# Pacing of the final chunk's slot-table scatter DMAs on the GpSimd queue in stage A

A Trainium2 kernel in raw Bass, reviewed for correctness before it was run.

## The reference

~~~python
import numpy as np
import jax
import jax.numpy as jnp
def _softmax(x, axis=-1):
    return jax.nn.softmax(x, axis=axis)
def _gelu(x):
    return jax.nn.gelu(x, approximate=True)
def _silu(x):
    return jax.nn.silu(x)
def _sigmoid(x):
    return jax.nn.sigmoid(x)
def _layernorm(x, axis=-1, eps=1e-05):
    m = jnp.mean(x, axis=axis, keepdims=True)
    v = jnp.var(x, axis=axis, keepdims=True)
    return (x - m) / jnp.sqrt(v + eps)
def _scatter_add(tgt, idx, src, axis=0):
    return tgt.at[idx].add(src)
def _segment_sum(src, seg, n):
    return jax.ops.segment_sum(src, seg, n)
kernel_name = 'mk_prb_d1_jaxref_r4_622d3a'
def setup_inputs(seed: int=0):
    np.random.seed(seed)
    _w = jnp.asarray
    def _L0_attn_setup():
        import jax, jax.numpy as jnp
        import numpy as np
        N_HEAD = 16
        N_KV = 4
        N_EMBD = 512
        HEAD_DIM = N_EMBD // N_HEAD
        GROUP = N_HEAD // N_KV
        key = jax.random.key(seed)
        ks = jax.random.split(key, 5)
        B, S = (2, 512)
        scale = 0.02
        return {'x': jax.random.normal(ks[0], (B, S, N_EMBD), dtype=jnp.float32), 'Wq': jax.random.normal(ks[1], (N_EMBD, N_EMBD), dtype=jnp.float32) * scale, 'Wk': jax.random.normal(ks[2], (N_EMBD, N_EMBD // GROUP), dtype=jnp.float32) * scale, 'Wv': jax.random.normal(ks[3], (N_EMBD, N_EMBD // GROUP), dtype=jnp.float32) * scale, 'Wo': jax.random.normal(ks[4], (N_EMBD, N_EMBD), dtype=jnp.float32) * scale}
    _L0_attn_in = _L0_attn_setup()
    def _L0_ffn_setup():
        import jax, jax.numpy as jnp
        import numpy as np
        B, S, H = (1, 256, 512)
        I = 352
        E = 32
        K = 6
        G = 8
        TG = 3
        NSH = 2
        SCALE = 16.0
        C = 96
        def _moe_forward(x3, gate_w, w_gate_up, w_down, ws_gate_up, ws_down):
            b, s, h = x3.shape
            x = x3.reshape(-1, h)
            T = x.shape[0]
            logits = x @ gate_w.T
            grouped = logits.reshape(T, G, E // G)
            group_scores = jnp.max(grouped, axis=-1)
            _, group_idx = jax.lax.top_k(group_scores, TG)
            group_keep = jnp.zeros((T, G), bool).at[jnp.arange(T)[:, None], group_idx].set(True)
            masked = jnp.where(group_keep[..., None], grouped, 0.0)
            scores = masked.reshape(T, E)
            probs = jax.nn.softmax(scores.astype(jnp.float32), axis=-1)
            topk_w, topk_idx = jax.lax.top_k(probs, K)
            topk_w = topk_w * SCALE
            flat_e = topk_idx.reshape(-1)
            tok_idx = jnp.repeat(jnp.arange(T), K)
            oh = jax.nn.one_hot(flat_e, E, dtype=jnp.int32)
            pos = jnp.take_along_axis(jnp.cumsum(oh, axis=0) - 1, flat_e[:, None], axis=1)[:, 0]
            valid = pos < C
            slot = jnp.where(valid, flat_e * C + pos, E * C)
            buf = jnp.zeros((E * C + 1, h), x.dtype).at[slot].set(x[tok_idx])
            xb = buf[:E * C].reshape(E, C, h)
            gu = jnp.einsum('ech,ehf->ecf', xb, w_gate_up)
            g, u = jnp.split(gu, 2, axis=-1)
            act = jax.nn.silu(g) * u
            yb = jnp.einsum('eci,eih->ech', act, w_down)
            yflat = jnp.concatenate([yb.reshape(E * C, h), jnp.zeros((1, h), yb.dtype)], axis=0)
            y_pairs = yflat[slot].reshape(T, K, h)
            out = jnp.einsum('tk,tkh->th', topk_w.astype(x.dtype), y_pairs)
            gu_s = x @ ws_gate_up
            gs, us = jnp.split(gu_s, 2, axis=-1)
            out = out + jax.nn.silu(gs) * us @ ws_down
            return out.reshape(b, s, h)
        key = jax.random.key(seed)
        ks = jax.random.split(key, 6)
        s = 0.02
        return {'hidden_states': jax.random.normal(ks[0], (B, S, H), jnp.float32), 'gate_w': jax.random.normal(ks[1], (E, H), jnp.float32) * s, 'w_gate_up': jax.random.normal(ks[2], (E, H, 2 * I), jnp.float32) * s, 'w_down': jax.random.normal(ks[3], (E, I, H), jnp.float32) * s, 'ws_gate_up': jax.random.normal(ks[4], (H, 2 * I * NSH), jnp.float32) * s, 'ws_down': jax.random.normal(ks[5], (I * NSH, H), jnp.float32) * s}
    _L0_ffn_in = _L0_ffn_setup()
    _d = {'L0_attn_x': _L0_attn_in['x'], 'L0_attn_Wq': _L0_attn_in['Wq'], 'L0_attn_Wk': _L0_attn_in['Wk'], 'L0_attn_Wv': _L0_attn_in['Wv'], 'L0_attn_Wo': _L0_attn_in['Wo'], 'L0_ffn_gate_w': _L0_ffn_in['gate_w'], 'L0_ffn_w_gate_up': _L0_ffn_in['w_gate_up'], 'L0_ffn_w_down': _L0_ffn_in['w_down'], 'L0_ffn_ws_gate_up': _L0_ffn_in['ws_gate_up'], 'L0_ffn_ws_down': _L0_ffn_in['ws_down']}
    _x0 = _d['L0_attn_x']
    _d['L0_attn_x'] = jax.random.normal(jax.random.fold_in(jax.random.key(seed), 1), (4, 2048, 512), dtype=_x0.dtype)
    del _x0
    return _d
def reference(L0_attn_x, L0_attn_Wq, L0_attn_Wk, L0_attn_Wv, L0_attn_Wo, L0_ffn_gate_w, L0_ffn_w_gate_up, L0_ffn_w_down, L0_ffn_ws_gate_up, L0_ffn_ws_down):
    def _L0_attn_ref(x, Wq, Wk, Wv, Wo):
        import jax, jax.numpy as jnp
        import numpy as np
        N_HEAD = 16
        N_KV = 4
        N_EMBD = 512
        HEAD_DIM = N_EMBD // N_HEAD
        GROUP = N_HEAD // N_KV
        B, S, _ = x.shape
        scale = HEAD_DIM ** (-0.5)
        q = (x @ Wq).reshape(B, S, N_KV, GROUP, HEAD_DIM)
        k = (x @ Wk).reshape(B, S, N_KV, HEAD_DIM)
        v = (x @ Wv).reshape(B, S, N_KV, HEAD_DIM)
        scores = jnp.einsum('bqkgd,bskd->bkgqs', q, k) * scale
        causal = jnp.triu(jnp.ones((S, S), dtype=bool), k=1)
        scores = jnp.where(causal, jnp.finfo(scores.dtype).min, scores)
        attn = jax.nn.softmax(scores, axis=-1)
        out = jnp.einsum('bkgqs,bskd->bqkgd', attn, v)
        out = out.reshape(B, S, N_EMBD)
        return out @ Wo
    def _L0_ffn_ref(hidden_states, gate_w, w_gate_up, w_down, ws_gate_up, ws_down):
        import jax, jax.numpy as jnp
        import numpy as np
        B, S, H = (1, 256, 512)
        I = 352
        E = 32
        K = 6
        G = 8
        TG = 3
        NSH = 2
        SCALE = 16.0
        C = 96
        def _moe_forward(x3, gate_w, w_gate_up, w_down, ws_gate_up, ws_down):
            b, s, h = x3.shape
            x = x3.reshape(-1, h)
            T = x.shape[0]
            logits = x @ gate_w.T
            grouped = logits.reshape(T, G, E // G)
            group_scores = jnp.max(grouped, axis=-1)
            _, group_idx = jax.lax.top_k(group_scores, TG)
            group_keep = jnp.zeros((T, G), bool).at[jnp.arange(T)[:, None], group_idx].set(True)
            masked = jnp.where(group_keep[..., None], grouped, 0.0)
            scores = masked.reshape(T, E)
            probs = jax.nn.softmax(scores.astype(jnp.float32), axis=-1)
            topk_w, topk_idx = jax.lax.top_k(probs, K)
            topk_w = topk_w * SCALE
            flat_e = topk_idx.reshape(-1)
            tok_idx = jnp.repeat(jnp.arange(T), K)
            oh = jax.nn.one_hot(flat_e, E, dtype=jnp.int32)
            pos = jnp.take_along_axis(jnp.cumsum(oh, axis=0) - 1, flat_e[:, None], axis=1)[:, 0]
            valid = pos < C
            slot = jnp.where(valid, flat_e * C + pos, E * C)
            buf = jnp.zeros((E * C + 1, h), x.dtype).at[slot].set(x[tok_idx])
            xb = buf[:E * C].reshape(E, C, h)
            gu = jnp.einsum('ech,ehf->ecf', xb, w_gate_up)
            g, u = jnp.split(gu, 2, axis=-1)
            act = jax.nn.silu(g) * u
            yb = jnp.einsum('eci,eih->ech', act, w_down)
            yflat = jnp.concatenate([yb.reshape(E * C, h), jnp.zeros((1, h), yb.dtype)], axis=0)
            y_pairs = yflat[slot].reshape(T, K, h)
            out = jnp.einsum('tk,tkh->th', topk_w.astype(x.dtype), y_pairs)
            gu_s = x @ ws_gate_up
            gs, us = jnp.split(gu_s, 2, axis=-1)
            out = out + jax.nn.silu(gs) * us @ ws_down
            return out.reshape(b, s, h)
        return _moe_forward(hidden_states, gate_w, w_gate_up, w_down, ws_gate_up, ws_down)
    x = L0_attn_x
    xn = _layernorm(x, axis=-1)
    x = x + _L0_attn_ref(xn, L0_attn_Wq, L0_attn_Wk, L0_attn_Wv, L0_attn_Wo) + _L0_ffn_ref(xn, L0_ffn_gate_w, L0_ffn_w_gate_up, L0_ffn_w_down, L0_ffn_ws_gate_up, L0_ffn_ws_down)
    return x
_drawn_inputs = setup_inputs
def setup_inputs(seed=0):
    import zlib
    import numpy as np
    out = dict(_drawn_inputs(seed))
    spreads = {}
    factors = {'L0_attn_Wq': 8.0,
     'L0_attn_Wk': 8.0,
     'L0_attn_Wv': 4.237,
     'L0_attn_Wo': 4.354,
     'L0_ffn_gate_w': 5.536,
     'L0_ffn_w_gate_up': 4.155,
     'L0_ffn_w_down': 4.193,
     'L0_ffn_ws_gate_up': 3.367,
     'L0_ffn_ws_down': 3.372}
    for name, (base, spread) in spreads.items():
        noise = np.random.default_rng([zlib.crc32(name.encode()), seed]).standard_normal(out[name].shape)
        drawn = base * np.exp(spread * noise) if base else spread * noise
        out[name] = jnp.asarray(drawn.astype(out[name].dtype))
    for name, factor in factors.items():
        out[name] = (out[name] * factor).astype(out[name].dtype)
    return out
~~~

## The kernel before

This version passed the check below.

Parts that the change does not touch are left out, as marked.

~~~python
from collections import deque
from contextlib import ExitStack
import concourse.bass as bass
from concourse import mybir
ALU = mybir.AluOpType
ACT = mybir.ActivationFunctionType
AX = mybir.AxisListType
F32 = mybir.dt.float32
F32R = mybir.dt.float32r
BF16 = mybir.dt.bfloat16
U32 = mybir.dt.uint32
ds = bass.ds
P = 128
B, S, D = 4, 2048, 512
T = B * S
NH, NKV, HD = 16, 4, 32
GROUP = NH // NKV
KC = D // P
CH = 512
NT = CH // P
NC = T // CH
JC = S // CH
SCALE = HD ** -0.5
EPS = 1e-5
E, TOPK, NG, TG, CAP, I = 32, 6, 8, 3, 96, 352
GE = E // NG
ROUTE_SCALE = 16.0
ISH = 2 * I
FM = (ISH + P - 1) // P
FT = ISH - (FM - 1) * P
NOSLOT = 100000.0
IC = (I + P - 1) // P
IT = I - (IC - 1) * P
NKT = S // P
BG = B * NKV
NEG = -1.0e30
LOWEST = -3.0e38
C_Q, C_K, C_V, C_GU = 0, D, D + P, D + 2 * P
WCOL = C_GU + 2 * ISH
R3 = 3 * HD
R = 3
MROW = GROUP * NKT
NQ = 4
WEXP = KC * 2 * I
WDN = (I + P - 1) // P * D
def carried(nc, ctx):
    def sb(name, shape, dt=F32):
        return ctx.enter_context(nc.sbuf_tensor(name, shape, dt))
    def sem(name):
        return ctx.enter_context(nc.semaphore(name))
# ... lines 51 to 111 left out
def stage_a(nc, t, car):
    ctx = ExitStack()
    with ctx:
        def sb(name, shape, dt=F32):
            return ctx.enter_context(nc.sbuf_tensor(name, shape, dt))
        def ps(name, shape):
            return ctx.enter_context(nc.psum_tensor(name, shape, F32))
        def sem(name):
            return ctx.enter_context(nc.semaphore(name))
# ... lines 121 to 142 left out
        lg = sb("lg", [P, NT, E])
        gm = sb("gm", [P, NT, NG])
        gt = sb("gt", [P, NT, NG, NG])
        eq = sb("eq", [P, NT, NG, NG])
        rank = sb("rank", [P, NT, NG])
        keep = sb("keep", [P, NT, NG])
        sc = sb("sc", [P, NT, E])
        rmax = sb("rmax", [P, NT])
        shf = sb("shf", [P, NT, E])
        pe_ = sb("pexp", [P, NT, E])
        rs = sb("rs", [P, NT])
        rr = sb("rr", [P, NT])
        prob = sb("prob", [P, NT, E])
        v8 = sb("v8", [P, NT, 8])
        i8 = sb("i8", [P, NT, 8], U32)
        i8f = sb("i8f", [P, NT, 8])
        oh = sb("oh", [P, NT, TOPK, E])
        mask = sb("mask", [P, NT, E], BF16)
        cnt = sb("cnt", [P, E])
        pos = sb("pos", [P, NT, E])
        ovf = sb("ovf", [P, NT, E])
        slt = sb("slt", [P, NT, E])
        ohs = sb("ohs", [P, NT, TOPK, E])
        slk = sb("slk", [P, NT, TOPK])
        slot = sb("slot", [P, NT, TOPK], U32)
        pay = sb("pay", [P, NT, TOPK, 2], U32)
        tokf = sb("tokf", [P, NT])
        empty = sb("empty", [CAP, E, 2], U32)
        ACCB = 3
        acc = ps("acc", [P, ACCB, CH])
        xtp = ps("xtp", [P, 2, CH])
        yp = ps("yp", [P, 2, D])
        smp = ps("smp", [P, CH])
        cst_in = sem("cst_in")
        w_in = [sem(f"w_in{n}") for n in range(2 * NT)]
        g_in = sem("g_in")
        g_hi_done = sem("g_hi_done")
        g_lo_done = sem("g_lo_done")
        w_hi_done = sem("w_hi_done")
        w_lo_done = sem("w_lo_done")
        init_v = sem("init_v")
        x_in = sem("x_in")
        x_first = [sem(f"x_first{i}") for i in range(NT)]
        xr_in = sem("xr_in")
        xn_out = sem("xn_out")
        qkv_out = sem("qkv_out")
        y_out = car["base_out"]
        tab_out = sem("tab_out")
        tab_init = sem("tab_init")
        acc_done = sem("acc_done")
        xt_done = sem("xt_done")
        vt_psum = sem("vt_psum")
        lt_psum = sem("lt_psum")
        pos_psum = sem("pos_psum")
        y_done = sem("y_done")
        qhi_done = sem("qhi_done")
        qlo_done = sem("qlo_done")
        v_done = sem("v_done")
        l_done = sem("l_done")
        vt_done = sem("vt_done")
        lt_read = sem("lt_read")
        pos_read = sem("pos_read")
        shf_done = sem("shf_done")
        pexp_done = sem("pexp_done")
        mask_done = sem("mask_done")
        slots_done = sem("slots_done")
        ln_done = sem("ln_done")
        x_free = sem("x_free")
        sil_done = sem("sil_done")
        glu_done = sem("glu_done")
        hhi_done = sem("hhi_done")
        hlo_done = sem("hlo_done")
        xhi_done = sem("xhi_done")
        xlo_done = sem("xlo_done")
        ysb_done = sem("ysb_done")
        upt_done = sem("upt_done")
        var_done = sem("var_done")
        dev_done = sem("dev_done")
        rstd_done = sem("rstd_done")
        dve_pass, pe_pass, sp_pass, pool_pass = (sem(f"{e}_pass_a") for e in ("dve", "pe", "sp", "pool"))
        chain = sem("chain")
        NACC = NKV + 3 + 2 * FM - 1
        FIRST_F = NKV + 3
        blocks = [(C_K, 2 * P), (C_Q, D)]
        blocks += [(a, min(CH, WCOL - a)) for a in range(C_GU, WCOL, CH)]
        pieces = []
        for a, n in blocks:
            for k in range(KC):
                pieces.append((t["w_a"][k * P:(k + 1) * P, a:a + n], w_hi[:, k, a:a + n], w_lo[:, k, a:a + n], n))
        NEAR = 2 * KC
        def split_by(col):
            return KC * (1 + max(n for n, (a, w) in enumerate(blocks) if a <= col < a + w))
        for m in range(FM):
            pieces.append((t["w_d"][m * P:(m + 1) * P, :], d_hi[:, m, :], d_lo[:, m, :], D))
        NPC = len(pieces)
        stg = [y_sb[:, i, :] for i in range(NT)] + [v_f[:], sil[:], h_sb[:], v_t[:].rearrange("p t d -> p (t d)")]
        NST = len(stg)
        LATE = NPC - FM
        place = [n % NST for n in range(LATE)] + [0, 1, 2, 3, 5, 6]
        def staged(n):
            return stg[place[n]][:, 0:pieces[n][3]]
        def earlier(n):
            return [m for m in range(n) if place[m] == place[n]]
        iota_e = cst[:, 0:E]
        tri = cst[:, E:E + NG * NG].rearrange("p (a b) -> p a b", b=NG)
        tok0 = cst[:, E + NG * NG:]
        x_d = t["x"].rearrange("(c t p) d -> c p t d", p=P, t=NT)
        xn_d = t["xn"][0:T, :].rearrange("(c t p) d -> c p t d", p=P, t=NT)
        base_d = t["base"][0:T, :].rearrange("(c t p) d -> c p t d", p=P, t=NT)
        v_d = t["v"].rearrange("(c t p) d -> c p t d", p=P, t=NT)
        def chunk(ap, c):
            return ap[c] if isinstance(c, int) else ap[ds(c, 1)].rearrange("o p t d -> (o p) t d")
        def columns(ap4, c):
            if isinstance(c, int):
                return ap4[c // JC, :, :, (c % JC) * CH:(c % JC + 1) * CH].rearrange("g p s -> p g s")
            return ap4[ds(c // JC, 1), :, :, ds((c % JC) * CH, CH)].rearrange("o g p s -> (o p) g s")
        block = ctx.enter_context(nc.Block())
        @block.sync
        def _(sp):
            for i in range(NT):
                sp.dma_start(x_sb[:, i, :], x_d[0][:, i, :]).then_inc(x_first[i], 16)
            for n, (src, hi, lo, cols) in enumerate(pieces):
                if n == LATE:
                    sp.wait_ge(ln_done, NT)
                    sp.dma_start(x_sb[:], chunk(x_d, 1)).then_inc(x_in, 16)
                if earlier(n):
                    sp.wait_ge(w_lo_done, earlier(n)[-1] + 1)
                sp.dma_start(staged(n), src).then_inc(w_in[place[n]], 16)
            sp.dma_start(car["bias"][:, CH - P:CH], t["cmask"]).then_inc(car["bias_in"], 16)
            sp.dma_start(t["tab"].rearrange("(s e) w -> s e w", e=E), empty[:]).then_inc(tab_init, 16)
            sp.dma_start(chunk(xn_d, 0), xn[:]).then_inc(xn_out, 16)
            def body(c, nxt, nxt2):
                sp.wait_ge(ysb_done, c * NT + 2)
                sp.sem_inc(sp_pass, 1)
                sp.dma_start(y_sb[:], chunk(x_d, c)).then_inc(xr_in, 16)
                if not nxt:
                    sp.wait_ge(xn_out, 16 * NC)
                    sp.wait_ge(xt_done, NC * KC)
                    load_weights(sp, t, 0, car["wgu0"], car["wdn0"], car["w_in"][0])
                sp.wait_ge(qlo_done, c * (NKV + 1) + NKV + 1)
                sp.sem_inc(sp_pass, 1)
                sp.wait_ge(qhi_done, c * (NKV + 1) + NKV + 1)
                sp.sem_inc(sp_pass, 1)
                sp.dma_start(columns(t["q_hi"], c), qk_hi[:, 0:NKV, :].bitcast(F32)).then_inc(qkv_out, 16)
                sp.dma_start(columns(t["q_lo"], c), qk_lo[:, 0:NKV, :].bitcast(F32)).then_inc(qkv_out, 16)
                sp.dma_start(columns(t["k_hi"], c), qk_hi[:, NKV:NKV + 1, :].bitcast(F32)).then_inc(qkv_out, 16)
                sp.dma_start(columns(t["k_lo"], c), qk_lo[:, NKV:NKV + 1, :].bitcast(F32)).then_inc(qkv_out, 16)
                sp.wait_ge(vt_done, c + 1)
                sp.sem_inc(sp_pass, 1)
                sp.dma_start(chunk(v_d, c), v_t[:]).then_inc(qkv_out, 16)
                if nxt:
                    sp.wait_ge(ln_done, c * NT + 2 * NT)
                    sp.sem_inc(sp_pass, 1)
                    sp.dma_start(chunk(xn_d, c + 1), xn[:]).then_inc(xn_out, 16)
                if nxt2:
                    sp.dma_start(x_sb[:], chunk(x_d, c + 2)).then_inc(x_in, 16)
                if not nxt:
                    sp.wait_ge(acc_done, NC * NACC)
                    for part in range(JC // 2):
                        load_qk(sp, t, car, 0, 0, part)
                if nxt:
                    sp.wait_ge(ysb_done, c * NT + NT + 2)
                    sp.sem_inc(sp_pass, 1)
                    sp.dma_start(chunk(base_d, c), y_sb[:]).then_inc(y_out, 16)
                    sp.wait_ge(y_out, c * 16 + 16)
                    sp.sem_inc(sp_pass, 1)
            sp.wait_ge(w_lo_done, NPC)
            with sp.Fori(0, NC - 2) as c:
                body(c, True, True)
            body(NC - 2, True, False)
            body(NC - 1, False, False)
            sp.wait_ge(tab_init, 48)
            sp.wait_ge(xn_out, 16 * NC)
            sp.wait_ge(qkv_out, 80 * NC)
        @block.gpsimd
        def _(pool):
            pool.wait_ge(tab_init, 48)
            def store_entries(tiles):
                for i in tiles:
                    for k in range(TOPK):
                        nc.gpsimd.indirect_dma_start(
                            t["tab"], bass.IndirectOffsetOnAxis(ap=slot[:, i, k:k + 1], axis=0),
                            pay[:, i, k, :], None, bounds_check=E * CAP - 1, oob_is_err=False,
                        ).then_inc(tab_out, 16)
            with pool.Fori(0, NC - 1) as c:
                pool.wait_ge(slots_done, c + 1)
                pool.sem_inc(pool_pass, 1)
                store_entries([0])
                pool.wait_ge(y_done, c * NT + 1)
                pool.sem_inc(pool_pass, 1)
                store_entries([1])
                for i in (2, 3):
                    pool.wait_ge(acc_done, c * NACC + NACC + 3 * i - 5)
                    pool.sem_inc(pool_pass, 1)
                    store_entries([i])
                pool.wait_ge(tab_out, c * (16 * NT * TOPK) + 16 * NT * TOPK)
                pool.sem_inc(pool_pass, 1)
            pool.wait_ge(slots_done, NC)
            pool.sem_inc(pool_pass, 1)
            for i in range(NT):
                store_entries([i])
                if i < NT - 1:
                    pool.wait_ge(tab_out, 16 * TOPK * (NT * (NC - 1) + i + 1))
        @block.scalar
        def _(act):
            def deviation(c):
                act.wait_ge(var_done, 2 * c + 2)
                nc.scalar.activation(dev[:], var[:], ACT.Sqrt).then_inc(dev_done, 1)
            act.dma_start(cst[:], t["cst"]).then_inc(cst_in, 16)
            act.dma_start(uppf[:], t["upper"]).then_inc(cst_in, 16)
            act.dma_start(ident[:], t["ident"]).then_inc(cst_in, 16)
            act.dma_start(g_f[:], t["w_g"]).then_inc(g_in, 16)
            act.wait_ge(init_v, 4)
            act.dma_start(t["xn"][T:T + CAP, :], xn[0:CAP, 0, :]).then_inc(tab_init, 16)
            act.dma_start(t["base"][T:T + CAP, :], xn[0:CAP, 0, :]).then_inc(tab_init, 16)
            deviation(0)
            def whi(ns):
                for n in ns:
                    act.wait_ge(w_in[place[n]], 16 * (len(earlier(n)) + 1))
                    nc.scalar.activation(pieces[n][1], staged(n), ACT.Copy).then_inc(w_hi_done, 1)
            act.wait_ge(g_in, 16)
            nc.scalar.activation(gw[:, :, 0:E], g_f[:], ACT.Copy).then_inc(g_hi_done, 1)
            whi(range(KC))
            def xhi(c, ks=range(KC)):
                for k in ks:
                    act.wait_ge(xt_done, c * KC + k + 1)
                    nc.scalar.activation(x_hi[:, k, :], xtp[:, k % 2, :], ACT.Copy).then_inc(xhi_done, 1)
            def logits(c):
                act.wait_ge(acc_done, c * NACC + 1)
                nc.scalar.activation(l_f[:], acc[0:2 * E, 0, :], ACT.Copy).then_inc(l_done, 1)
            def body(c, nxt, begin=False):
                def high(i):
                    act.wait_ge(acc_done, c * NACC + i + 3)
                    nc.scalar.activation(qk_hi[:, i, :], acc[:, (i + 2) % ACCB, :], ACT.Copy).then_inc(qhi_done, 1)
                if not begin:
                    logits(c)
                act.wait_ge(acc_done, c * NACC + 2)
                nc.scalar.activation(v_f[:], acc[:, 1, :], ACT.Copy).then_inc(v_done, 1)
                act.wait_ge(qkv_out, c * 80)
                high(0)
                if begin:
                    whi(range(LATE, LATE + 2))
                high(1)
                if begin:
                    whi(range(LATE + 2, LATE + 4))
                act.wait_ge(vt_psum, c + 1)
                nc.scalar.activation(v_t[:].rearrange("p t d -> p (t d)"), smp[:], ACT.Copy).then_inc(vt_done, 1)
                high(2)
                if begin:
                    whi(range(LATE + 4, NPC))
                act.wait_ge(shf_done, c + 1)
                nc.scalar.activation(pe_[:], shf[:], ACT.Exp).then_inc(pexp_done, 1)
                high(3)
                high(4)
                if nxt:
                    deviation(c + 1)
                if begin:
                    act.wait_ge(w_lo_done, NPC)
                for m in range(FM):
                    last = m == FM - 1
                    rows = FT if last else P
                    i = FIRST_F + 2 * m
                    act.wait_ge(acc_done, c * NACC + i + 1)
                    act.wait_ge(glu_done, c * FM + m + FM)
                    nc.scalar.activation(sil[0:rows, :], acc[0:rows, i % ACCB, :], ACT.Silu).then_inc(sil_done, 1)
                    act.wait_ge(glu_done, c * FM + m + 1 + FM)
                    nc.scalar.activation(h_hi[0:rows, m, :], h_sb[0:rows, :], ACT.Copy).then_inc(hhi_done, 1)
                if nxt:
                    act.wait_ge(acc_done, c * NACC + NACC)
                    xhi(c + 1)
            act.wait_ge(init_v, 1)
            xhi(0, (0, 1))
            whi(range(KC, NEAR))
            xhi(0, (2, 3))
            whi(range(NEAR, NEAR + 2))
            logits(0)
            whi(range(NEAR + 2, LATE))
            act.wait_ge(w_lo_done, LATE)
            body(0, True, True)
            with act.Fori(0, NC - 2) as c:
                body(c + 1, True)
            body(NC - 1, False)
            act.wait_ge(tab_out, 16 * NT * TOPK * NC)
            act.dma_start(car["ids"], t["tab"].rearrange("(s e) w -> s e w", e=E)).then_inc(car["tok_in"], 16)
        @block.vector
        def _(dve):
            N_CHAIN = 20
            count = [0]
            def link(ins, c):
                count[0] += 1
                ins.then_inc(chain, 1)
                dve.wait_ge(chain, c * N_CHAIN + count[0])
            V = nc.vector
            V.memset(ones[:], float(E)).then_inc(init_v, 1)
            V.memset(cnt[:], 0.0).then_inc(init_v, 1)
            V.memset(empty[:], 0).then_inc(init_v, 1)
            V.memset(xn[:, 0, :], 0.0).then_inc(init_v, 1)
            dve.sem_inc(glu_done, FM)
            dve.sem_inc(ysb_done, 2)
            dve.wait_ge(cst_in, 48)
            V.tensor_scalar(before[:], uppf[:], float(E), None, ALU.mult).then_inc(init_v, 1)
            V.tensor_copy(tokf[:], tok0).then_inc(init_v, 1)
            dve.wait_ge(init_v, 4)
            V.tensor_scalar(empty[:, :, 0], tok0[0:CAP, 0:1].to_broadcast([CAP, E]), float(T), None,
                            ALU.add).then_inc(init_v, 1)
            dve.wait_ge(init_v, 7)
            def ln_stats(c, begin=False):
                if not begin:
                    dve.wait_ge(x_in, c * 16)
                for i in range(NT):
                    if begin:
                        dve.wait_ge(x_first[i], 16)
                    V.bn_stats(out=stats[:, i, :], in_=x_sb[:, i, :]).then_inc(x_free, 1)
            def ln_variance(c):
                dve.wait_ge(x_free, c * NT + NT)
                dve.sem_inc(dve_pass, 1)
                for i in range(NT):
                    last = V.bn_aggr(out=mv[:, i, :], in_=stats[:, i, :])
                last.then_inc(var_done, 1)
                dve.wait_ge(var_done, 2 * c + 1)
                V.tensor_scalar(var[:], mv[:, :, 1], EPS, None, ALU.add).then_inc(var_done, 1)
            def ln_inverse(c):
                dve.wait_ge(dev_done, c + 1)
                V.reciprocal(rstd[:], dev[:]).then_inc(rstd_done, 1)
                dve.wait_ge(rstd_done, c * 5 + 1)
                V.tensor_tensor(nwt[:], var[:], rstd[:], ALU.mult).then_inc(rstd_done, 1)
                dve.wait_ge(rstd_done, c * 5 + 2)
                V.tensor_tensor(nwt[:], nwt[:], rstd[:], ALU.mult).then_inc(rstd_done, 1)
                dve.wait_ge(rstd_done, c * 5 + 3)
                V.tensor_scalar(nwt[:], nwt[:], -0.5, 1.5, ALU.mult, ALU.add).then_inc(rstd_done, 1)
                dve.wait_ge(rstd_done, c * 5 + 4)
                V.tensor_tensor(rstd[:], rstd[:], nwt[:], ALU.mult).then_inc(rstd_done, 1)
            def ln_scale(c):
                dve.wait_ge(rstd_done, c * 5 + 5)
                dve.wait_ge(tab_init, 32)
                dve.wait_ge(xn_out, c * 16)
                dve.wait_ge(xt_done, c * KC)
                for i in range(NT):
                    V.tensor_scalar(xn[:, i, :], x_sb[:, i, :], mv[:, i, 0:1], rstd[:, i:i + 1],
                                    ALU.subtract, ALU.mult).then_inc(ln_done, 1)
            def xlo(c, ks=range(KC)):
                for k in ks:
                    dve.wait_ge(xhi_done, c * KC + k + 1)
                    V.tensor_tensor(x_lo[:, k, :], xtp[:, k % 2, :], x_hi[:, k, :].bitcast(F32),
                                    ALU.subtract).then_inc(xlo_done, 1)
            ln_stats(0, True)
            ln_variance(0)
            ln_inverse(0)
            ln_scale(0)
            def wlo(ns):
                for n in ns:
                    dve.wait_ge(w_hi_done, n + 1)
                    V.tensor_tensor(pieces[n][2], staged(n), pieces[n][1].bitcast(F32),
                                    ALU.subtract).then_inc(w_lo_done, 1)
            dve.wait_ge(g_hi_done, 1)
            V.tensor_tensor(gw[:, :, E:2 * E], g_f[:], gw[:, :, 0:E].bitcast(F32), ALU.subtract).then_inc(g_lo_done, 1)
            xlo(0, (0, 1))
            wlo(range(KC))
            xlo(0, (2, 3))
            wlo(range(KC, LATE))
            def body(c, nxt, begin=False):
                count[0] = 0
                def low(i):
                    dve.wait_ge(qhi_done, c * (NKV + 1) + i + 1)
                    V.tensor_tensor(qk_lo[:, i, :], acc[:, (i + 2) % ACCB, :], qk_hi[:, i, :].bitcast(F32),
                                    ALU.subtract).then_inc(qlo_done, 1)
                dve.wait_ge(lt_psum, c + 1)
                V.tensor_reduce(lg[:], smp[:, 0:2 * NT * E].rearrange("p (t h e) -> p t e h", h=2, e=E), AX.X,
                                ALU.add).then_inc(lt_read, 1)
                dve.wait_ge(lt_read, c + 1)
                link(V.tensor_reduce(gm[:].rearrange("p t g -> p (t g)"),
                                     lg[:].rearrange("p t (g e) -> p (t g) e", g=NG), AX.X, ALU.max), c)
                other = gm[:].unsqueeze(2).to_broadcast([P, NT, NG, NG])
                own = gm[:].unsqueeze(3).to_broadcast([P, NT, NG, NG])
                V.tensor_tensor(gt[:], other, own, ALU.is_gt)
                link(V.tensor_tensor(eq[:], other, own, ALU.is_equal), c)
                link(V.tensor_tensor(eq[:], eq[:], tri.unsqueeze(1).to_broadcast([P, NT, NG, NG]), ALU.mult), c)
                link(V.tensor_tensor(gt[:], gt[:], eq[:], ALU.add), c)
                link(V.tensor_reduce(rank[:].rearrange("p t g -> p (t g)"),
                                     gt[:].rearrange("p t a b -> p (t a) b"), AX.X, ALU.add), c)
                low(0)
                link(V.tensor_scalar(keep[:], rank[:], float(TG), None, ALU.is_lt), c)
                link(V.tensor_tensor(sc[:].rearrange("p t (g e) -> p t g e", g=NG),
                                     lg[:].rearrange("p t (g e) -> p t g e", g=NG),
                                     keep[:].unsqueeze(3).to_broadcast([P, NT, NG, GE]), ALU.mult), c)
                link(V.tensor_reduce(rmax[:], sc[:], AX.X, ALU.max), c)
                V.tensor_tensor(shf[:], sc[:], rmax[:].unsqueeze(2).to_broadcast([P, NT, E]),
                                ALU.subtract).then_inc(shf_done, 1)
                if begin:
                    wlo(range(LATE, LATE + 2))
                low(1)
                if nxt:
                    ln_stats(c + 1)
                    ln_variance(c + 1)
                if begin:
                    wlo(range(LATE + 2, LATE + 4))
                low(2)
                if begin:
                    wlo(range(LATE + 4, NPC))
                dve.wait_ge(pexp_done, c + 1)
                link(V.tensor_reduce(rs[:], pe_[:], AX.X, ALU.add), c)
                link(V.reciprocal(rr[:], rs[:]), c)
                link(V.tensor_tensor(prob[:], pe_[:], rr[:].unsqueeze(2).to_broadcast([P, NT, E]), ALU.mult), c)
# ... lines 546 to 554 left out
                link(V.tensor_copy(i8f[:], i8[:]), c)
                link(V.tensor_tensor(oh[:], iota_e.unsqueeze(1).unsqueeze(1).to_broadcast([P, NT, TOPK, E]),
                                     i8f[:, :, 0:TOPK].unsqueeze(3).to_broadcast([P, NT, TOPK, E]),
                                     ALU.is_equal), c)
                with nc.allow_low_precision(reason="sums of zeros and at most one 1 are exact"):
# ... lines 560 to 589 left out
                def entries():
                    link(V.tensor_tensor(ohs[:], oh[:], slt[:].unsqueeze(2).to_broadcast([P, NT, TOPK, E]),
                                         ALU.mult), c)
                    link(V.tensor_reduce(slk[:], ohs[:], AX.X, ALU.add), c)
                    dve.wait_ge(tab_out, c * (16 * NT * TOPK))
                    V.tensor_copy(slot[:], slk[:])
                    V.tensor_copy(pay[:, :, :, 0], tokf[:].unsqueeze(2).to_broadcast([P, NT, TOPK]))
                    link(V.tensor_scalar(pay[:, :, :, 1].bitcast(F32), v8[:, :, 0:TOPK], ROUTE_SCALE, None,
                                         ALU.mult), c)
                    V.tensor_scalar(tokf[:], tokf[:], float(CH), None, ALU.add).then_inc(slots_done, 1)
# ... lines 600 to 618 left out
                if not nxt:
                    V.memset(car["mx"][:], LOWEST).then_inc(init_v, 1)
                    V.memset(car["bias"][:, 0:CH - P], 0.0).then_inc(init_v, 1)
                    dve.wait_ge(acc_done, NC * NACC)
                    for kst in car["kst"]:
                        V.memset(kst[R3:R3 + 1, :].bitcast(F32), 1.0).then_inc(init_v, 1)
# ... lines 625 to 634 left out
            body(0, True, True)
            with dve.Fori(0, NC - 2) as c:
                body(c + 1, True)
            body(NC - 1, False)
        @block.tensor
        def _(pe):
            M = nc.tensor.matmul
# ... lines 642 to 742 left out
            pe.wait_ge(init_v, 7)
            with pe.Fori(0, NC - 1) as c:
                body(c, True)
            body(NC - 1, False)
def maxima_pieces():
    pieces = []
# ... lines 749 to 761 left out
AHEAD = 20
PIECES_OF_PAIR = (7, 6, 7, 9, 8, 8, 7, 9, 8, 8, 12, 6, 8, 10, 8, 7, 9, 8, 8, 7)
# ... lines 764 to 777 left out
def negate_block(dve, att, mred, c):
    n = c % JC
    V = dve
# ... lines 781 to 797 left out
def carried_to_b(nc, ctx, car):
    def sb(name, shape, dt=F32):
        return ctx.enter_context(nc.sbuf_tensor(name, shape, dt))
    def sem(name):
        return ctx.enter_context(nc.semaphore(name))
# ... lines 803 to 816 left out
def stage_m(nc, t, car, att):
    ctx = ExitStack()
    with ctx:
        def sb(name, shape, dt=F32):
            return ctx.enter_context(nc.sbuf_tensor(name, shape, dt))
        def ps(name, shape):
            return ctx.enter_context(nc.psum_tensor(name, shape, F32))
        def sem(name):
            return ctx.enter_context(nc.semaphore(name))
# ... lines 826 to 852 left out
        NM = maxima_by_step()[AHEAD]
        ends = [n for n in block_ends() if n < NM]
        LAST = E - 2
        AHEAD_OF_ROWS = 10
# ... lines 857 to 880 left out
        def _(pool):
# ... lines 882 to 890 left out
            for n in range(NQ):
                gather(n)
            pool.wait_ge(car["base_out"], 16 * NC)
            for n in range(1, E - 1):
                if n + NQ - 1 < E:
# ... lines 896 to 926 left out
        def _(dve):
            V = nc.vector
# ... lines 929 to 963 left out
        def _(pe):
            M, TR = nc.tensor.matmul, nc.tensor.transpose
# ... lines 966 to 1026 left out
def stage_b(nc, t, car, att):
    ctx = ExitStack()
    with ctx:
        def sb(name, shape, dt=F32):
            return ctx.enter_context(nc.sbuf_tensor(name, shape, dt))
        def ps(name, shape):
            return ctx.enter_context(nc.psum_tensor(name, shape, F32))
        def sem(name):
            return ctx.enter_context(nc.semaphore(name))
        def two(name, shape, dt=F32):
            return [sb(f"{name}{p}", shape, dt) for p in range(2)]
        LAG = 2
        RP, HELD = 14, 7
# ... lines 1040 to 1044 left out
        EL = GROUP * CH // P
# ... lines 1046 to 1050 left out
        NB = 7
# ... lines 1052 to 1070 left out
        NK = len(steps)
        NU = GROUP * NK
        fours = [n for n, (j, kt, r) in enumerate(steps) if r < 0 and kt % 4 == 0]
        NF = len(fours)
        ADDS = 6
        END = BG - 1
# ... lines 1077 to 1081 left out
        INVERTED, SCALED = LAG + 5, LAG + 8
# ... lines 1083 to 1096 left out
        NM = len(pieces)
# ... lines 1098 to 1217 left out
        def _(pool):
# ... lines 1219 to 1222 left out
            def group(bg, prev):
                for k in range(NK):
# ... lines 1225 to 1239 left out
                    for gi, f in enumerate(fours):
                        G = bg * NF + gi
# ... lines 1242 to 1317 left out
        def _(dve):
            V = nc.vector
# ... lines 1320 to 1358 left out
        def _(pe):
            M, TR = nc.tensor.matmul, nc.tensor.transpose
# ... lines 1361 to 1455 left out
def stage_c(nc, t, car):
    ctx = ExitStack()
    with ctx:
        def sb(name, shape, dt=F32):
            return ctx.enter_context(nc.sbuf_tensor(name, shape, dt))
        def sem(name):
            return ctx.enter_context(nc.semaphore(name))
# ... lines 1463 to 1470 left out
        LAST = BG * JC - 1
        NQ = 4
        y = [sb(f"y_c{q}", [P, NT, D]) for q in range(NQ)]
        ops = ctx.enter_context(nc.psum_tensor("cps", [P, 8, D], F32))
# ... lines 1475 to 1497 left out
        def _(sp):
# ... lines 1499 to 1515 left out
            for q in range(NQ - 1):
                load_base(sp, q, q)
            with sp.Fori(0, NC // NQ - 1) as i:
                body(i, True)
            body(NC // NQ - 1, False)
        @block.gpsimd
        def _(pool):
# ... lines 1523 to 1525 left out
        def _(act):
# ... lines 1527 to 1541 left out
            body(0, False)
            with act.Fori(0, NC // NQ - 1) as i:
                body(i + 1)
            store(NC - 1, NQ - 1)
            for q in range(NQ):
                act.wait_ge(y_st[q], 16 * (NC // NQ) + (16 if q == NQ - 1 else 0))
        @block.vector
        def _(dve):
            V = nc.vector
# ... lines 1551 to 1566 left out
            for part in range(NT):
                cols = slice(part * P, (part + 1) * P)
                V.reciprocal(rden[LAST % 2][:, cols], den[LAST % 2][:, cols]).then_inc(rden_done, 1)
            with dve.Fori(0, NC // NQ - 2) as i:
                body(i + 1, True)
            body(NC // NQ - 1, False)
        @block.tensor
        def _(pe):
            pe.sem_inc(o_done, 2 * NT)
            pe.wait_ge(w_lo, KC)
            pe.wait_ge(car["lo_first"], KC)
            with pe.Fori(0, NC // 2) as i:
                for p in range(2):
                    c = 2 * i + p
# ... lines 1581 to 1589 left out
def host_constants(np):
    tri = np.tril(np.ones((NG, NG), np.float32), -1).reshape(-1)
    row = np.concatenate([np.arange(E), tri]).astype(np.float32)
    cst = np.concatenate([np.tile(row, (P, 1)), (np.arange(P)[:, None] + P * np.arange(NT)[None, :])], 1)
# ... lines 1594 to 1609 left out
def scratch(nc, out, dbg=()):
    def dram(name, shape, dt):
        return nc.dram_tensor(name, shape, dt, **({"kind": "ExternalOutput"} if name in dbg else {})).ap()
# ... lines 1613 to 1617 left out
def kernel(**inputs):
# ... lines 1619 to 1623 left out
    for name, a in {**host_layout(_np, inputs), **host_constants(_np)}.items():
        arrays[f"in_{name}"] = a
        t[name] = nc.dram_tensor(f"in_{name}", a.shape, mybir.dt.from_np(a.dtype), kind="ExternalInput").ap()
    t["out"] = nc.dram_tensor("out", [T, D], F32, kind="ExternalOutput").ap()
# ... lines 1628 to 1639 left out
~~~

## The change

The last chunk's routing entries are scattered into the slot table by 24 indirect DMAs, six for each of four token tiles. Earlier, the queue drained completely after each tile before the next was issued. The change lets two tiles be in flight, issuing tile `i` once tile `i - 2` is counted complete. This should hide DMA completion latency at the end of the stage while still bounding the number of outstanding DMAs.

~~~diff
--- before.py
+++ after.py
@@ -339,11 +339,11 @@
                 pool.sem_inc(pool_pass, 1)
             pool.wait_ge(slots_done, NC)
             pool.sem_inc(pool_pass, 1)
             for i in range(NT):
+                if i > 1:
+                    pool.wait_ge(tab_out, 16 * TOPK * (NT * (NC - 1) + i - 1))
                 store_entries([i])
-                if i < NT - 1:
-                    pool.wait_ge(tab_out, 16 * TOPK * (NT * (NC - 1) + i + 1))
         @block.scalar
         def _(act):
             def deviation(c):
                 act.wait_ge(var_done, 2 * c + 2)
~~~

## The check

The check is the build for the chip, then a run in the instruction-level simulator with its race detector on. The run must end, and the outputs must be finite and agree with the reference within bounds. The ways it can end:

A. it passes
B. a data race: two accesses to the same memory (SBUF, PSUM or DRAM) that nothing orders, a PSUM bank conflict among them
C. a semaphore race: a wait that different increments can meet, or an increment or clear that is not ordered with a wait and can change what the wait sees
D. deadlock or hang: instructions wait on each other for ever, whether the build finds the cycle, the simulator stops, or the run times out
E. NaN or inf turns up in an output or on the way
F. wrong values: finite, but they differ from the reference by more than the check allows
G. a read of memory that was never written or still holds another tile's data, or an access out of bounds
H. the build refuses the kernel: no space, an operand or instruction that the hardware rules do not allow, or a check of the builder such as low-precision accumulation
I. the chip stops the program with an error

## The review, before the run

**Scope.** Only the GpSimd tail after `pool.Fori(0, NC - 1)` changes. It touches the DRAM table `t["tab"]`, the SBUF tiles `slot` and `pay`, and the semaphore `tab_out`.

**Count at entry.** NC = 16, NT = 4, TOPK = 6, and each DMA adds 16. The loop body issues 24 DMAs and ends with `pool.wait_ge(tab_out, c * (16 * NT * TOPK) + 16 * NT * TOPK)`. After 15 trips the semaphore stands at exactly 5760 with nothing in flight.

**The old tail.** Tile 0 brings the semaphore to 5856, and the wait is for 5856. Tile 1 brings it to 5952, and the wait is for 5952. Tile 2 brings it to 6048, and the wait is for 6048. Each wait asks for everything issued so far, so only one set of increments can meet it.

**The new tail.**
- Tiles 0 and 1 are issued together: twelve DMAs, possible total 5952.
- At `i = 2` the wait is `16 * 6 * (60 + 1)` = 5856, which is six completions out of twelve in flight.
- At `i = 3` the wait is `16 * 6 * (60 + 2)` = 5952. Up to eighteen DMAs can have been issued, with a possible total of 6048.

The author means "tile `i - 2` has landed", but the semaphore does not record which DMA incremented it. Three DMAs of tile 0 and three of tile 1 also reach 5856, and so do partial engine counts from all twelve. The Trainium skill, "DMA: Bandwidth & Descriptors", says a DMA is spread over engines that finish independently. It says DMAs in flight on one semaphore can satisfy a threshold before the earlier one has landed, and it asks for one semaphore per in-flight slot. Issue order on one GpSimd queue does not repair this.

**How the rest of the kernel treats the same pattern.** The four first loads use four semaphores, `x_first[i]`. Staged weight pieces use `w_in[place[n]]`, one per slot. `dve.wait_ge(tab_init, 32)` looks partial against a total of 48. However, the third increment comes from SP's store of `empty`, issued after all the weight pieces. SP waits for `ln_done` before the late pieces, so that store follows the first `ln_scale`. The visible waits on shared DMA semaphores ask for the complete count. The new waits are the exception.

**Does the ambiguity corrupt data?** Probably not.
- `slot` and `pay` are not rewritten after chunk 15. DVE's last overwrite guard is `dve.wait_ge(tab_out, c * (16 * NT * TOPK))`, at 5760.
- Valid slots are distinct, and overflow indices are dropped by `bounds_check=E * CAP - 1`.
- The reader of the table waits for the whole sum, `act.wait_ge(tab_out, 16 * NT * TOPK * NC)` = 6144, before loading `car["ids"]`.

The waits serve only as throttles, but a detector that checks semaphore waits need not care whether a hazard follows.

**Checked and safe.**
- Deadlock: the thresholds 5856 and 5952 are reachable from DMAs already issued.
- Total increments are unchanged at 6144.
- Table writes: the loop already leaves 24 scatters unordered among themselves and passed, so twelve or eighteen add no new kind of overlap.
- Initialisation of `tab` is still ordered by `pool.wait_ge(tab_init, 48)`.
- Queue depth does not exceed the 24 the loop may hold.
- Shapes, dtypes, PSUM use and numerics are unchanged.

**Least trusted place.** `pool.wait_ge(tab_out, 16 * TOPK * (NT * (NC - 1) + i - 1))`, first at `i = 2`. The main way it passes is if the simulator orders completions on a single GpSimd queue; nothing in the code shows that it does.

Chances: A 20%, B 4%, C 70%, D 2%, E 0.5%, F 1.5%, G 1%, H 0.5%, I 0.5%.

Forecast: C.

## The result

The version failed with a semaphore race.

~~~text
SemaphoreRace: Pool (I-395) waits for semaphore $153 tab_out >= 5856, which can be met by Pool (I-359) (incremented it to 5776), Pool (I-362) (incremented it to 5792), Pool (I-365) (incremented it to 5808), Pool (I-368) (incremented it to 5824), Pool (I-371) (incremented it to 5840), Pool (I-374) (incremented it to 5856) and also by Pool (I-377) (incremented it to 5872), Pool (I-380) (incremented it to 5888), Pool (I-383) (incremented it to 5904), Pool (I-386) (incremented it to 5920), Pool (I-389) (incremented it to 5936), Pool (I-392) (incremented it to 5952): on hardware the wait may pass after either.
~~~

## The repair

A later version passed the same check. Against the failing version:

~~~diff
--- before.py
+++ after.py
@@ -181,18 +181,19 @@
         w_hi_done = sem("w_hi_done")
         w_lo_done = sem("w_lo_done")
         init_v = sem("init_v")
         x_in = sem("x_in")
         x_first = [sem(f"x_first{i}") for i in range(NT)]
         xr_in = sem("xr_in")
         xn_out = sem("xn_out")
         qkv_out = sem("qkv_out")
         y_out = car["base_out"]
+        tab_last = [sem(f"tab_last{i}") for i in range(NT)]
         tab_out = sem("tab_out")
         tab_init = sem("tab_init")
         acc_done = sem("acc_done")
         xt_done = sem("xt_done")
         vt_psum = sem("vt_psum")
         lt_psum = sem("lt_psum")
         pos_psum = sem("pos_psum")
         y_done = sem("y_done")
         qhi_done = sem("qhi_done")
@@ -311,44 +312,44 @@
                 body(c, True, True)
             body(NC - 2, True, False)
             body(NC - 1, False, False)
             sp.wait_ge(tab_init, 48)
             sp.wait_ge(xn_out, 16 * NC)
             sp.wait_ge(qkv_out, 80 * NC)
         @block.gpsimd
         def _(pool):
             pool.wait_ge(tab_init, 48)
-            def store_entries(tiles):
+            def store_entries(tiles, landed=tab_out):
                 for i in tiles:
                     for k in range(TOPK):
                         nc.gpsimd.indirect_dma_start(
                             t["tab"], bass.IndirectOffsetOnAxis(ap=slot[:, i, k:k + 1], axis=0),
                             pay[:, i, k, :], None, bounds_check=E * CAP - 1, oob_is_err=False,
-                        ).then_inc(tab_out, 16)
+                        ).then_inc(landed, 16)
             with pool.Fori(0, NC - 1) as c:
                 pool.wait_ge(slots_done, c + 1)
                 pool.sem_inc(pool_pass, 1)
                 store_entries([0])
                 pool.wait_ge(y_done, c * NT + 1)
                 pool.sem_inc(pool_pass, 1)
                 store_entries([1])
                 for i in (2, 3):
                     pool.wait_ge(acc_done, c * NACC + NACC + 3 * i - 5)
                     pool.sem_inc(pool_pass, 1)
                     store_entries([i])
                 pool.wait_ge(tab_out, c * (16 * NT * TOPK) + 16 * NT * TOPK)
                 pool.sem_inc(pool_pass, 1)
             pool.wait_ge(slots_done, NC)
             pool.sem_inc(pool_pass, 1)
             for i in range(NT):
                 if i > 1:
-                    pool.wait_ge(tab_out, 16 * TOPK * (NT * (NC - 1) + i - 1))
-                store_entries([i])
+                    pool.wait_ge(tab_last[i - 2], 16 * TOPK)
+                store_entries([i], tab_last[i])
         @block.scalar
         def _(act):
             def deviation(c):
                 act.wait_ge(var_done, 2 * c + 2)
                 nc.scalar.activation(dev[:], var[:], ACT.Sqrt).then_inc(dev_done, 1)
             act.dma_start(cst[:], t["cst"]).then_inc(cst_in, 16)
             act.dma_start(uppf[:], t["upper"]).then_inc(cst_in, 16)
             act.dma_start(ident[:], t["ident"]).then_inc(cst_in, 16)
             act.dma_start(g_f[:], t["w_g"]).then_inc(g_in, 16)
@@ -416,19 +417,21 @@
             xhi(0, (2, 3))
             whi(range(NEAR, NEAR + 2))
             logits(0)
             whi(range(NEAR + 2, LATE))
             act.wait_ge(w_lo_done, LATE)
             body(0, True, True)
             with act.Fori(0, NC - 2) as c:
                 body(c + 1, True)
             body(NC - 1, False)
-            act.wait_ge(tab_out, 16 * NT * TOPK * NC)
+            act.wait_ge(tab_out, 16 * NT * TOPK * (NC - 1))
+            for landed in tab_last:
+                act.wait_ge(landed, 16 * TOPK)
             act.dma_start(car["ids"], t["tab"].rearrange("(s e) w -> s e w", e=E)).then_inc(car["tok_in"], 16)
         @block.vector
         def _(dve):
             N_CHAIN = 20
             count = [0]
             def link(ins, c):
                 count[0] += 1
                 ins.then_inc(chain, 1)
                 dve.wait_ge(chain, c * N_CHAIN + count[0])
~~~

## Which parts matter

Each of these was run through the same check:

- only the part of the repair at lines 190 to 190 (from `tab_out = sem("tab_out")`) of the failing version: failed with a semaphore race, as before
- only the part of the repair at lines 320 to 320 (from `def store_entries(tiles):`) of the failing version: failed with a semaphore race, as before
- the repair without its part at lines 326 to 326 (from `).then_inc(tab_out, 16)`) of the failing version: deadlocked ("DeadlockException: Deadlock detected! / simulate(): machine quiescent with 5 timeline(s) still parked — deadlock: /   core 0 I-2271: parked on SemWait { wait: SyncWait { sync_type: semaphore, id: 97, ant_name: Some("barrier_Pool_Activation_PE_DVE_SP_release"), wait_mode: sem_ge_imm, wait_value: Some(1), wait_reg: None }, receive_overhead_ns: 12 }")
- the repair without its part at lines 344 to 345 (from `pool.wait_ge(tab_out, 16 * TOPK * (NT * (NC - 1) + i - 1))`) of the failing version: failed with a semaphore race, as before
- the repair without its part at lines 425 to 425 (from `act.wait_ge(tab_out, 16 * NT * TOPK * NC)`) of the failing version: deadlocked ("DeadlockException: Deadlock detected! / simulate(): machine quiescent with 5 timeline(s) still parked — deadlock: /   core 0 I-2267: parked on SemWait { wait: SyncWait { sync_type: semaphore, id: 97, ant_name: Some("barrier_Pool_Activation_PE_DVE_SP_release"), wait_mode: sem_ge_imm, wait_value: Some(1), wait_reg: None }, receive_overhead_ns: 12 }")

## Why

**The fault.** The cause is the new wait in the GpSimd tail: `pool.wait_ge(tab_out, 16 * TOPK * (NT * (NC - 1) + i - 1))`. Moved ahead of `store_entries([i])`, and one tile lower than what the old tail had already waited for at that point, it asks for a partial count while two tiles share one semaphore.

**Arithmetic.** Each `store_entries([i])` issues TOPK = 6 indirect DMAs, and each adds 16, so a tile is worth 96. The loop runs NC - 1 = 15 trips of 24 DMAs and ends each trip on the complete count, so `tab_out` enters the tail at 15 × 384 = 5760.

- Tiles 0 and 1 are issued with no wait between them. Together they can raise the semaphore to 5760 + 192 = 5952.
- At `i = 2` the wait is for 16 × 6 × (60 + 1) = 5856, which is one tile's worth out of two in flight.

The tool's message has these numbers. I-395 waits for 5856. In simulated order I-359 to I-374, six DMAs, take the count from 5760 through 5776 to 5856; these are tile 0. I-377 to I-392, six more, take it on through 5872 to 5952; these are tile 1. Nothing makes tile 1's increments wait for tile 0's, so either set, or a mixture, can meet the threshold. Issue from the same engine did not count as ordering.

The wait at `i = 3`, for 5952 with up to 18 DMAs issued, has the same shape. The message names only the first wait.

The old tail asked for 5856, 5952 and 6048, each time everything issued so far, so there was no second set of increments.

**The repair.** Each tail tile gets its own semaphore. `store_entries([i], tab_last[i])` sends tile `i`'s six increments to `tab_last[i]`, and `pool.wait_ge(tab_last[i - 2], 16 * TOPK)` asks for 96, which is that semaphore's whole total. Only tile `i - 2` can meet it. This cures the ambiguity rather than hiding it, because the wait now means that tile `i - 2` has landed and two tiles still overlap.

The partial runs show how the pieces depend on each other:

- The semaphore declaration alone, or the `landed=tab_out` parameter alone, fails with the same race. They are only support for the other lines.
- Without the change of the tail's wait and call, the race stays. Those two lines are needed to remove it.
- Without `.then_inc(landed, 16)` the run deadlocks. By the code, Pool issues tiles 0 and 1, which still increment `tab_out`, and then waits at `i = 2` for `tab_last[0]`, which nothing increments.
- Without the change of the scalar engine's last wait the run deadlocks. By the code, tail stores now go to `tab_last`, so `tab_out` stops at 5760, while the scalar engine, before loading `car["ids"]`, waits for 16 × 4 × 6 × 16 = 6144.

Both deadlock messages name only a barrier wait, so which instruction is stuck first is read from the code.

The new waits on the scalar engine do not remove the race. They keep the table read ordered after the last chunk's scatters. A repair without the four per-tile waits but with the lowered `tab_out` wait was not run.

**Not settled.** No run shows whether two semaphores, one for each tile in flight, would have been enough, nor whether the overlap saves time.

## On a chip

On a chip the wait could pass before tile 0 has landed: the Trainium skill, "DMA: Bandwidth & Descriptors", says DMAs in flight on one semaphore can fill a threshold for each other. In the lines shown this only loosens a throttle, because no visible code rewrites `slot` or `pay` after the last chunk and the table's reader waits for the full 6144. So wrong data is not shown, though some lines are left out and no hardware run is given.

## The review in hindsight

The forecast of C was right, and the deciding step was the comparison of threshold with possible total: "which is six completions out of twelve in flight". The tool's message lists those same twelve DMAs, from 5776 to 5952, against 5856.

Two further steps held up. The review compared the old tail, where each wait asked for everything issued, with the new one. It also separated the semaphore question from the data question and saw that the waits being mere throttles need not satisfy a semaphore check.

The remaining doubt, whether the simulator orders completions on a single GpSimd queue, is answered by the run: it did not treat them as ordered. No real flaw stands out.

## What to carry to other kernels

When a DMA wait is relaxed so that more transfers overlap, compare its threshold with the total that semaphore could reach from all DMAs, of any engine, that may have been issued before the wait passes. If the threshold is smaller and nothing makes the later increments wait for the counted ones, the count does not name a particular transfer, even when all of them come from one engine; give each group in flight its own semaphore and wait for its whole total. After moving increments to new semaphores, revisit every other wait on the old one: here leaving the final reader's wait unchanged deadlocked.
